# A change to a kernel

A Trainium2 kernel in Tile. Each change is traced through the code before it is run; then its result is given, and at the end why.

## The inputs

From the reference program:

~~~python
kernel_name = 'mk_gnn_preln_d2_gnn_r8_15b216'
~~~

The reference program's inputs, by name, type and shape:

~~~text
x: float32 [12500, 128]
src: int32 [400000]
dst: int32 [400000]
edge_attr_64: float32 [400000, 64]
edge_type_8: int32 [400000]
edge_weight1: float32 [400000, 1]
L0_gnn_We1: float32 [320, 32]
L0_gnn_be1: float32 [32]
L0_gnn_We2: float32 [32, 128]
L0_gnn_be2: float32 [128]
L0_gnn_Wn1: float32 [256, 64]
L0_gnn_bn1: float32 [64]
L0_gnn_Wn2: float32 [64, 128]
L0_gnn_bn2: float32 [128]
L1_gnn_W: float32 [8, 128, 128]
L1_gnn_b: float32 [8, 128]
~~~

## The kernel

This version passes the check below.

~~~python
from contextlib import ExitStack
import concourse.bass as bass
import concourse.tile as tile
from concourse import mybir
from concourse.bass import ds
from concourse._compat import with_exitstack
F32 = mybir.dt.float32
F32R = mybir.dt.float32r
BF16 = mybir.dt.bfloat16
I32 = mybir.dt.int32
AF = mybir.ActivationFunctionType
OP = mybir.AluOpType
AX = mybir.AxisListType
ENG = mybir.EngineType
PSUM = bass.MemoryType.PSUM
DRAM = bass.MemoryType.DRAM
P = 128
D = 128
DE = 64
R = 8
N = 12500
E = 400000
EPS = 1e-5
NJ = -(-N // P)
NP = P * NJ
GJ = 7
CT = 8
CE = CT * P
SC = 3
ST = SC * CT
NT = -(-E // P)
NC = -(-E // CE)
NS = -(-NC // SC)
NSP = NS + NS % 2
NCP = NSP * SC
NTP = NCP * CT
CR = next(i for i in range(P, 0, -1) if NCP % i == 0)
CQ = NCP // CR
WB = 42
WR = 3 * WB
T0 = 12 * CT
NONE = 16384
LAG = 60
X1 = "x1"
LEAST = [(N * s * SC * CE) // E - LAG for s in range(NS)]
@with_exitstack
def gnn_kernel(
    ctx: ExitStack,
    tc: tile.TileContext,
    x: bass.AP,
    src: bass.AP,
    dst_t: bass.AP,
    et: bass.AP,
    ew: bass.AP,
    dst_c: bass.AP,
    dst_s: bass.AP,
    ea: bass.AP,
    we1: bass.AP,
    be1: bass.AP,
    we2: bass.AP,
    be2: bass.AP,
    wn1: bass.AP,
    bn1: bass.AP,
    wn2: bass.AP,
    bn2: bass.AP,
    w: bass.AP,
    b: bass.AP,
    eye: bass.AP,
    iota: bass.AP,
    nodes: bass.AP,
    least: bass.AP,
    out: bass.AP,
):
    nc = tc.nc
    const = ctx.enter_context(tc.tile_pool(name="const", bufs=1))
    dram = ctx.enter_context(tc.tile_pool(name="dram", bufs=1, space=DRAM))
    tab_a = dram.tile([NP, 32], F32, name="tab_a")
    tab_cb = dram.tile([NP * 3, 96], BF16, name="tab_cb")
    agg0_d = dram.tile([NP + P, D], F32, name="agg0_d")
    x1_d = dram.tile([NP + P, D], F32, name="x1_d")
    agg_d = dram.tile([NP + P, D], F32, name="agg_d")
    tab_h = dram.tile([NP + P, R * D], F32, name="tab_h")
    rel_d = dram.tile([NCP, CE], BF16, name="rel_d")
    ends_d = dram.tile([2, NCP], F32, name="ends_d")
    span_d = dram.tile([1, NSP], F32, name="span_d")
    ident = const.tile([P, P], F32, name="ident")
    w_node = const.tile([P, P], F32, name="w_node")
    eps_t = const.tile([P, 1], F32, name="eps_t")
    nc.vector.memset(eps_t, EPS)
    src0 = const.tile([P, T0], I32, name="src0")
    src_sb = const.tile([P, NTP], I32, name="src_sb")
    iota_f = const.tile([P, P], F32, name="iota_f")
    nid = const.tile([WR, 1], F32, name="nid")
    nid_b = const.tile([WR, CE], BF16, name="nid_b")
    w_ea = const.tile([P, 64], F32, name="w_ea")
    w_e2 = const.tile([P, 4, D], F32, name="w_e2")
    w_msg = const.tile([P, 64], F32, name="w_msg")
    w_n2 = const.tile([P, 2 * D], F32, name="w_n2")
    b_e1 = const.tile([P, 1], F32, name="b_e1")
    b_e2 = const.tile([P, 1], F32, name="b_e2")
    b_n1 = const.tile([P, 1], F32, name="b_n1")
    b_n2 = const.tile([P, D], F32, name="b_n2")
    w_f = const.tile([P, R * D], F32, name="w_f")
    b_f = const.tile([P, R * D], F32, name="b_f")
    ew_sb = const.tile([P, NTP], F32, name="ew_sb")
    hidx_sb = const.tile([P, NTP], I32, name="hidx_sb")
    rel_t = const.tile([P, NTP], F32, name="rel_t")
    rel_s = const.tile([P, NTP], F32, name="rel_s")
    cidx = const.tile([1, NCP], I32, name="cidx")
    span = const.tile([1, NSP], I32, name="span")
    reach = const.tile([1, NSP], I32, name="reach")
    bad = const.tile([1, 1], I32, name="bad")
    base = const.tile([P, NSP], F32, name="base")
    gpool = ctx.enter_context(tc.tile_pool(name="gather", bufs=1))
    x_g = x[0:NP, :].rearrange("(p j) d -> p j d", j=NJ)
    a_g = tab_a.rearrange("(p j) d -> p j d", j=NJ)
    cb_g = tab_cb.rearrange("(p j q) d -> p j (q d)", j=NJ, q=3)
    groups, g = [], 0
    while g < NJ:
        n = min(GJ if g else 4, NJ - g)
        groups.append((g, n))
        g += n
    def zero(pool, table):
        zeros = pool.tile([P, 4, D], F32, name="zeros", bufs=1)
        nc.vector.memset(zeros, 0.0)
        rows = table.rearrange("(p j) d -> p j d", p=P)
        for g in range(0, NJ + 1, 4):
            n = min(4, NJ + 1 - g)
            nc.sync.dma_start(rows[:, g:g + n, :], zeros[:, :n, :])
        return zeros
    kept = tc.tile_pool(name="n0k", bufs=1)
    keep = kept.__enter__()
    with tc.tile_pool(name="n0", bufs=2) as pool, \
            tc.tile_pool(name="n0_ps", bufs=4, space=PSUM) as psum:
        warm = pool.tile([P, 1], F32, name="warm")
        nc.scalar.activation(warm, eps_t, AF.Sqrt)
        xs = []
        for i, (g, n) in enumerate(groups):
            xg = pool.tile([P, GJ, D], F32, name="xg", bufs=7)
            nc.sync.dma_start(xg[:, :n, :], x_g[:, g:g + n, :])
            xs.append(xg)
            if i == 0:
                nc.scalar.dma_start(ident, eye)
                nc.scalar.dma_start(w_node[:, 0:32], we1[0:D, :])
                nc.scalar.dma_start(w_node[:, 32:96], wn1[0:D, :])
                nc.scalar.dma_start(w_node[:, 96:128], we1[D:2 * D, :])
        nc.sync.dma_start(src0, src[:, 0:T0])
        acbs, xms, quads = [], [], []
        DVE_CENTRES = (0, len(groups) - 2, len(groups) - 1)
        def products():
            i, q, m, hT = quads.pop(0)
            (acb, rs), (g, n) = acbs[i], groups[i]
            pn = psum.tile([P, 4, P], F32, name="pn")
            for j in range(m):
                nc.tensor.matmul(pn[:, j, :], hT[:, j, :], w_node, start=True, stop=True)
            if i > len(groups) // 2 and q % 8:
                nc.vector.tensor_copy(acb[:, q:q + m, :], pn[:, :m, :])
            else:
                nc.scalar.copy(acb[:, q:q + m, :], pn[:, :m, :])
            if q + m == n:
                at = pool.tile([P, GJ, 32], F32, name="at")
                nc.vector.tensor_tensor(at[:, :n, :], acb[:, :, 0:32],
                                        rs[:, :, None].to_broadcast([P, n, 32]), op=OP.mult)
                nc.sync.dma_start(a_g[:, g:g + n, :], at[:, :n, :])
        def turned(i):
            n = groups[i][1]
            for q in range(0, n, 4):
                m = min(4, n - q)
                pt = psum.tile([P, 4, P], F32, name="pt")
                for j in range(m):
                    nc.tensor.transpose(pt[:, j, :], xms[i][:, q + j, :], ident)
                hT = pool.tile([P, 4, P], F32, name="hT", bufs=4)
                nc.scalar.activation(hT[:, :m, :], pt[:, :m, :], AF.Relu)
                quads.append((i, q, m, hT))
                if len(quads) > 2:
                    products()
        for i, (xg, (g, n)) in enumerate(zip(xs, groups)):
            if i % 4 == 0:
                g0 = g
                st = pool.tile([P, 4 * GJ, 6], F32, name="st")
                rs = keep.tile([P, 4 * GJ], F32, name=f"rs{g}")
            k = g - g0
            for j in range(n):
                nc.vector.bn_stats(st[:, k + j, :], xg[:, j, :])
            mean = pool.tile([P, GJ], F32, name="mean", bufs=4)
            nc.vector.tensor_add(mean[:, :n], st[:, k:k + n, 1], st[:, k:k + n, 4])
            nc.vector.tensor_scalar(mean[:, :n], mean[:, :n], 0.5, None, op0=OP.mult)
            xm = pool.tile([P, GJ, D], F32, name="xm", bufs=6)
            eng = nc.vector if i in DVE_CENTRES else nc.gpsimd
            eng.tensor_tensor(xm[:, :n, :], xg[:, :n, :],
                              mean[:, :n, None].to_broadcast([P, n, D]), op=OP.subtract)
            if i % 4 == 3 or i == len(groups) - 1:
                m = k + n
                dm = pool.tile([P, 4 * GJ], F32, name="dm")
                nc.vector.tensor_sub(dm[:, :m], st[:, :m, 1], st[:, :m, 4])
                var = pool.tile([P, 4 * GJ], F32, name="var")
                nc.vector.tensor_add(var[:, :m], st[:, :m, 2], st[:, :m, 5])
                sq = pool.tile([P, 4 * GJ], F32, name="sq")
                nc.vector.scalar_tensor_tensor(sq[:, :m], dm[:, :m], 0.25 * D, dm[:, :m],
                                               op0=OP.mult, op1=OP.mult)
                nc.vector.tensor_add(var[:, :m], var[:, :m], sq[:, :m])
                sd = pool.tile([P, 4 * GJ], F32, name="sd")
                nc.scalar.activation(sd[:, :m], var[:, :m], AF.Sqrt, bias=eps_t, scale=1.0 / D)
                nc.vector.reciprocal(rs[:, :m], sd[:, :m])
            acb = keep.tile([P, n, P], F32, name=f"acb{g}")
            acbs.append((acb, rs[:, k:k + n]))
            xms.append(xm)
            if i >= 3:
                turned(i - 3)
        for i in range(max(0, len(groups) - 3), len(groups)):
            turned(i)
        while quads:
            products()
    with tc.tile_pool(name="n1", bufs=2) as pool:
        nc.sync.dma_start(src_sb, src)
        nc.scalar.dma_start(iota_f, iota)
        nc.scalar.dma_start(nid, nodes)
        nc.vector.tensor_copy(nid_b, nid.to_broadcast([WR, CE]))
        nc.vector.memset(w_ea, 0.0)
        nc.vector.memset(w_e2, 0.0)
        nc.vector.memset(w_n2, 0.0)
        for i in range(2):
            nc.scalar.dma_start(w_ea[64 * i:64 * i + 64, 32 * i:32 * i + 32],
                                we1[2 * D:2 * D + DE, :])
            nc.scalar.dma_start(w_n2[64 * i:64 * i + 64, D * i:D * i + D], wn2)
            nc.scalar.dma_start(b_n1[64 * i:64 * i + 64, :], bn1)
        for i in range(4):
            nc.scalar.dma_start(w_e2[32 * i:32 * i + 32, i, :], we2)
            nc.scalar.dma_start(b_e1[32 * i:32 * i + 32, :], be1)
        nc.scalar.dma_start(w_msg, wn1[D:2 * D, :])
        nc.scalar.dma_start(b_e2, be2)
        nc.scalar.dma_start(b_n2, bn2.to_broadcast([P, D]))
        rows = pool.tile([CR, CQ, CE], I32, name="rows", bufs=1)
        nc.sync.dma_start(rows, dst_c.rearrange("(s c) e -> s c e", c=CQ))
        lo = pool.tile([CR, CQ], F32, name="lo", bufs=1)
        hi = pool.tile([CR, CQ], F32, name="hi", bufs=1)
        nc.vector.tensor_reduce(lo, rows, AX.X, OP.min)
        nc.sync.dma_start(ends_d[0:1, :].rearrange("o (s c) -> (o s) c", c=CQ), lo)
        rel = pool.tile([CR, CQ, CE], BF16, name="rel", bufs=1)
        nc.vector.tensor_sub(rel, rows, lo[:, :, None].to_broadcast([CR, CQ, CE]))
        nc.sync.dma_start(rel_d.rearrange("(s c) e -> s c e", c=CQ), rel)
        nc.vector.scalar_tensor_tensor(rows, rows, float(N), rows, op0=OP.is_lt, op1=OP.mult)
        nc.vector.tensor_reduce(hi, rows, AX.X, OP.max)
        nc.sync.dma_start(ends_d[1:2, :].rearrange("o (s c) -> (o s) c", c=CQ), hi)
        for (acb, rs), (g, n) in zip(acbs, groups):
            cb = pool.tile([P, GJ, 96], F32, name="cb")
            nc.vector.tensor_tensor(cb[:, :n, :], acb[:, :, 32:128],
                                    rs[:, :, None].to_broadcast([P, n, 96]), op=OP.mult)
            cs = pool.tile([P, GJ, 3, 96], BF16, name="cs")
            nc.scalar.copy(cs[:, :n, 0, :], cb[:, :n, :])
            nc.vector.tensor_sub(cb[:, :n, :], cb[:, :n, :], cs[:, :n, 0, :])
            nc.scalar.copy(cs[:, :n, 1, :], cb[:, :n, :])
            nc.vector.tensor_sub(cs[:, :n, 2, :], cb[:, :n, :], cs[:, :n, 1, :])
            nc.sync.dma_start(cb_g[:, g:g + n, :],
                              cs[:, :n, :, :].rearrange("p j q d -> p j (q d)"))
        los = pool.tile([1, NCP], F32, name="los", bufs=1)
        his = pool.tile([1, NCP], F32, name="his", bufs=1)
        nc.sync.dma_start(los, ends_d[0:1, :])
        nc.sync.dma_start(his, ends_d[1:2, :])
        slo = pool.tile([1, NSP], F32, name="slo", bufs=1)
        shi = pool.tile([1, NSP], F32, name="shi", bufs=1)
        nc.vector.tensor_scalar(cidx, los, 3.0, None, op0=OP.mult)
        nc.vector.tensor_reduce(slo, los.rearrange("o (s c) -> o s c", c=SC), AX.X, OP.min)
        nc.vector.tensor_reduce(shi, his.rearrange("o (s c) -> o s c", c=SC), AX.X, OP.max)
        nc.vector.tensor_copy(span, slo)
        nc.sync.dma_start(span_d, slo)
        nc.sync.dma_start(base, span_d.to_broadcast([P, NSP]))
        nc.sync.dma_start(rel_s.bitcast(I32), dst_s)
        nc.vector.tensor_sub(rel_s.rearrange("p (s t) -> p s t", t=ST),
                             rel_s.bitcast(I32).rearrange("p (s t) -> p s t", t=ST),
                             base[:, :, None].to_broadcast([P, NSP, ST]))
        zero(pool, agg0_d)
        v1 = pool.tile([1, NCP], F32, name="v1", bufs=1)
        vs = pool.tile([1, 3], F32, name="vs", bufs=1)
        nc.vector.scalar_tensor_tensor(v1, his, 1.0 - WB, los, op0=OP.add, op1=OP.subtract)
        nc.vector.tensor_reduce(vs[:, 0:1], v1[:, :NC], AX.X, OP.max)
        v2 = pool.tile([1, NSP], F32, name="v2", bufs=1)
        nc.vector.tensor_sub(v2, shi, slo)
        nc.vector.tensor_scalar(reach, v2, 1.0, None, op0=OP.add)
        nc.vector.tensor_scalar(v2, v2, 1.0 - P, None, op0=OP.add)
        nc.vector.tensor_reduce(vs[:, 1:2], v2[:, :NS], AX.X, OP.max)
        v3 = pool.tile([1, NS], F32, name="v3", bufs=1)
        nc.sync.dma_start(v3, least)
        nc.vector.tensor_sub(v3, v3, slo[:, :NS])
        nc.vector.tensor_reduce(vs[:, 2:3], v3, AX.X, OP.max)
        vm = pool.tile([1, 1], F32, name="vm", bufs=1)
        nc.vector.tensor_reduce(vm, vs, AX.X, OP.max)
        nc.vector.tensor_scalar(bad, vm, 0.0, None, op0=OP.is_gt)
    kept.__exit__(None, None, None)
    def gather_a(idx):
        gb = gpool.tile([P, CT, 32], F32, name="gb", bufs=16)
        for t in range(CT):
            nc.gpsimd.indirect_dma_start(
                out=gb[:, t, :], out_offset=None, in_=tab_a,
                in_offset=bass.IndirectOffsetOnAxis(ap=idx(t), axis=0))
        return gb
    class Edges:
        def __init__(self, pool, psum):
            self.pool, self.psum = pool, psum
        def load(self, c, row):
            self.eat = self.pool.tile([P, 512], F32, name="eat", bufs=5)
            nc.sync.dma_start(self.eat, ea[ds(c, 1), :, :].rearrange("o k e -> (o k) e"))
            self.win = self.pool.tile([WR, 96], BF16, name="win", bufs=8)
            nc.sync.dma_start(self.win, tab_cb[ds(row, WR), :])
        def load_rel(self, c):
            self.relb = self.pool.tile([WR, CE], BF16, name="relb", bufs=4)
            nc.sync.dma_start(self.relb, rel_d[c:c + 1, :].to_broadcast([WR, CE]))
        def ends_T(self):
            self.ohT = self.pool.tile([WR, CE], BF16, name="ohT", bufs=4)
            nc.vector.tensor_tensor(self.ohT, self.relb, nid_b, op=OP.is_equal)
        def ends_T_of(self, c, node):
            dstb = self.pool.tile([WR, CE], I32, name="dstb")
            nc.sync.dma_start(dstb, dst_c[ds(c, 1), :].to_broadcast([WR, CE]))
            self.ohT = self.pool.tile([WR, CE], BF16, name="ohT", bufs=4)
            nc.vector.tensor_scalar(self.ohT, dstb, node, None, op0=OP.is_equal)
        def first(self, gb):
            agT = self.pool.tile([P, 256], F32, name="agT", bufs=2)
            nc.vector.transpose(agT, gb.rearrange("p t f -> p (t f)"))
            pre = self.psum.tile([P, 256], F32, name="pre")
            for i in range(2):
                nc.tensor.matmul(pre[64 * i:64 * i + 64, :], w_ea,
                                 self.eat[:, 256 * i:256 * i + 256], start=True, stop=False)
            for a in range(4):
                nc.tensor.matmul(pre[32 * a:32 * a + 32, :], self.win[:, 64:96],
                                 self.ohT[:, 256 * a:256 * a + 256], start=False, stop=True)
            z = self.pool.tile([P, 256], F32, name="z", bufs=2)
            nc.vector.tensor_add(z, pre, agT)
            self.h1 = self.pool.tile([P, 256], F32, name="h1", bufs=2)
            nc.scalar.activation(self.h1, z, AF.Relu, bias=b_e1)
        def second(self):
            self.em = []
            for h in range(2):
                pm = self.psum.tile([P, 512], F32, name=f"pm{h}")
                for i in range(2):
                    a = 2 * h + i
                    nc.tensor.matmul(pm[:, 256 * i:256 * i + 256], w_e2[:, a, :], self.h1,
                                     start=True, stop=True)
                em = self.pool.tile([P, 512], F32, name=f"em{h}", bufs=2)
                nc.scalar.activation(em, pm, AF.Relu, bias=b_e2)
                self.em.append(em)
        def third(self):
            u = self.psum.tile([P, 512], F32, name="u")
            for h in range(2):
                nc.tensor.matmul(u[64 * h:64 * h + 64, :], self.win[:, 0:64],
                                 self.ohT[:, 512 * h:512 * h + 512], start=True, stop=False)
            for h in range(2):
                nc.tensor.matmul(u[64 * h:64 * h + 64, :], w_msg, self.em[h],
                                 start=False, stop=True)
            self.h2 = self.pool.tile([P, 512], F32, name="h2", bufs=2)
            nc.scalar.activation(self.h2, u, AF.Relu, bias=b_n1)
        def fourth(self):
            self.nm = self.pool.tile([P, CT, 2, D], F32R, name="nm", bufs=2)
            pq = [self.psum.tile([P, 4, D], F32, name=f"pq{k}") for k in range(2)]
            for k in range(2):
                for i in range(2):
                    nc.tensor.matmul(pq[k][:, 2 * i:2 * i + 2, :],
                                     self.h2[:, P * (2 * k + i):P * (2 * k + i) + P], w_n2,
                                     start=True, stop=True)
                v = self.pool.tile([P, 4, D], F32, name="v", bufs=3)
                nc.vector.tensor_add(v, pq[k], b_n2[:, None, :].to_broadcast([P, 4, D]))
                nm = self.nm[:, 4 * k:4 * k + 4, :, :]
                nc.scalar.activation(nm[:, :, 0, :], v, AF.Relu)
                nc.vector.scalar_tensor_tensor(nm[:, :, 1, :], v, 0.0, nm[:, :, 0, :],
                                               op0=OP.max, op1=OP.subtract)
        def ends(self, rel):
            self.oh = self.pool.tile([P, CT, P], F32R, name="oh", bufs=2)
            nc.vector.tensor_tensor(self.oh, iota_f[:, None, :].to_broadcast([P, CT, P]),
                                    rel[:, :, None].to_broadcast([P, CT, P]), op=OP.is_equal)
        def fifth(self, acc, start, stop):
            for i in range(CT):
                nc.tensor.matmul(acc, self.oh[:, i, :],
                                 self.nm[:, i, :, :].rearrange("p q d -> p (q d)"),
                                 start=(start and i == 0), stop=(stop and i == CT - 1))
    def window0(pool, row, n):
        aw = pool.tile([P, D], F32, name="aw0", bufs=2)
        nc.sync.dma_start(aw[:n, :], agg0_d[ds(row, n), :])
        return aw
    def add0(pool, aw, acc, n):
        a2 = pool.tile([P, D], F32, name="a20", bufs=2)
        nc.vector.tensor_add(a2[:n, :], aw[:n, :], acc[:n, 0:D])
        nc.vector.tensor_add(a2[:n, :], a2[:n, :], acc[:n, D:2 * D])
        return a2
    def norm(pool, xt):
        st = pool.tile([P, 6], F32, name="st1")
        nc.vector.bn_stats(st, xt)
        mv = pool.tile([P, 2], F32, name="mv1")
        nc.vector.bn_aggr(mv, st)
        sd = pool.tile([P, 1], F32, name="sd1")
        nc.scalar.activation(sd, mv[:, 1:2], AF.Sqrt, bias=eps_t)
        rs = pool.tile([P, 1], F32, name="rs1")
        nc.vector.reciprocal(rs, sd)
        t = pool.tile([P, D], F32, name="t1")
        nc.vector.tensor_scalar(t, xt, mv[:, 0:1], rs, op0=OP.subtract, op1=OP.mult)
        return t
    def first_x(pool, row):
        xt = pool.tile([P, D], F32, name="xt")
        nc.sync.dma_start(xt, x[ds(row, P), :])
        t = norm(pool, xt)
        x0 = pool.tile([P, D], F32, name="x0")
        nc.vector.scalar_tensor_tensor(x0, t, 0.0, xt, op0=OP.max, op1=OP.add)
        return x0
    def rows_h(pool, psum, row, x0, aw):
        x1 = pool.tile([P, D], F32, name="x1")
        nc.vector.tensor_add(x1, x0, aw)
        nc.sync.dma_start(x1_d[ds(row, P), :], x1)
        nc.sync.dma_start(out[ds(row, P), :], x1)
        t = norm(pool, x1)
        yield X1
        pt = psum.tile([P, 512], F32, name="ph")
        nc.tensor.transpose(pt[:, 0:P], t, ident)
        hT = pool.tile([P, P], F32, name="hT1")
        nc.scalar.activation(hT, pt[:, 0:P], AF.Relu)
        ht = pool.tile([P, R * D], F32, name="ht1")
        for k in range(0, R * D, 512):
            yield
            ph = psum.tile([P, 512], F32, name="ph")
            nc.tensor.matmul(ph, hT, w_f[:, k:k + 512], start=True, stop=True)
            nc.vector.tensor_add(ht[:, k:k + 512], ph, b_f[:, k:k + 512])
            nc.sync.dma_start(tab_h[ds(row, P), k:k + 512], ht[:, k:k + 512])
    def table_h(pool, psum, row):
        x0 = first_x(pool, row)
        aw = pool.tile([P, D], F32, name="aw1")
        nc.sync.dma_start(aw, agg0_d[ds(row, P), :])
        yield
        yield from rows_h(pool, psum, row, x0, aw)
    with tc.tile_pool(name="e0", bufs=2) as pool, \
            tc.tile_pool(name="e0_ps", bufs=1, space=PSUM) as psum:
        chunks, accs, work = {}, {}, []
        queued = []
        def tables(upto):
            while len(queued) < upto:
                work.append((table_h(pool, psum, len(queued) * P), []))
                queued.append(work[-1])
        def step():
            make, said = work[0]
            try:
                said.append(next(make))
            except StopIteration:
                work.pop(0)
        def load(c):
            e = Edges(pool, psum)
            row = nc.values_load(cidx[0:1, c:c + 1], engines=[ENG.SP], min_val=0,
                                 max_val=3 * (N - 1),
                                 skip_runtime_bounds_check_because="a chunk's least dst is a node")
            e.load_rel(c)
            e.load(c, nc.s_assert_within(
                row, 0, 3 * (NP - WB), skip_runtime_bounds_check_because="WB < NP - N"))
            chunks[c] = e
        def prepare():
            nc.sync.dma_start(w_f.rearrange("i (r o) -> i r o", r=R), w.rearrange("r i o -> i r o"))
            nc.sync.dma_start(b_f, b.to_broadcast([P, R * D]))
            yield
            nc.sync.dma_start(hidx_sb, et)
            nc.vector.scalar_tensor_tensor(hidx_sb, src_sb, float(R), hidx_sb,
                                           op0=OP.mult, op1=OP.add)
            yield
            nc.sync.dma_start(rel_t.bitcast(I32), dst_t)
            nc.vector.tensor_sub(rel_t.rearrange("p (s t) -> p s t", t=ST),
                                 rel_t.bitcast(I32).rearrange("p (s t) -> p s t", t=ST),
                                 base[:, :, None].to_broadcast([P, NSP, ST]))
            yield
            nc.sync.dma_start(ew_sb, ew)
            zeros = zero(pool, agg_d)
            nc.sync.dma_start(x1_d[NP:NP + P, :], zeros[:, 0, :])
        def sum_up(c):
            s, k = divmod(c, SC)
            if k == 0:
                row = nc.values_load(
                    span[0:1, s:s + 1], engines=[ENG.SP], min_val=0, max_val=N - 1,
                    skip_runtime_bounds_check_because="a span's least dst is a node")
                x0 = first_x(pool, row) if s == NS - 1 else None
                accs[s] = row, window0(pool, row, P), x0, psum.tile([P, 2 * D], F32, name="acc")
            row, aw, x0, acc = accs[s]
            stop = k == SC - 1 or c == NC - 1
            chunks.pop(c).fifth(acc, k == 0, stop)
            if not stop:
                return
            a2 = add0(pool, aw, acc, P)
            if s < NS - 1:
                nc.sync.dma_start(agg0_d[ds(row, P), :], a2)
                tables(NJ if s == NS - 2 else max(0, LEAST[s + 1] // P))
                return
            for make, said in work:
                while X1 not in said:
                    said.append(next(make))
            last = rows_h(pool, psum, row, x0, a2)
            next(last)
            while work:
                step()
            for _ in last:
                pass
        work.append((prepare(), []))
        AHEAD = 3
        for i in range(-AHEAD, NC + 1):
            if 0 <= i + AHEAD < NC:
                load(i + AHEAD)
            new, old = 0 <= i < NC, 0 <= i - 1 < NC
            if old and i == NC - 1:
                chunks[i - 1].fourth()
                chunks[i - 1].ends(rel_s[:, (i - 1) * CT:i * CT])
                sum_up(i - 1)
                old = False
            if new:
                chunks[i].ends_T()
                gb = gather_a(lambda t: (src0 if i * CT < T0 else src_sb)[
                    :, i * CT + t:i * CT + t + 1])
                chunks[i].first(gb)
            if old:
                chunks[i - 1].fourth()
                chunks[i - 1].ends(rel_s[:, (i - 1) * CT:i * CT])
            if new:
                chunks[i].second()
            if old:
                sum_up(i - 1)
            if new:
                chunks[i].third()
            for _ in range(2):
                if work and i > 4:
                    step()
    tab_hr = tab_h[0:NP, :].rearrange("n (r o) -> (n r) o", r=R)
    def gather_h(pool, idx):
        hg = pool.tile([P, D], F32, name="hg", bufs=24)
        nc.gpsimd.indirect_dma_start(
            out=hg, out_offset=None, in_=tab_hr,
            in_offset=bass.IndirectOffsetOnAxis(ap=idx, axis=0))
        return hg
    def sums(pool, iota_p, acc, hg, rel, ew_t, start, stop):
        oh = pool.tile([P, P], F32, name="oh1", bufs=4)
        nc.vector.tensor_scalar(oh, iota_p, rel, ew_t, op0=OP.is_equal, op1=OP.mult)
        nc.tensor.matmul(acc, oh, hg, start=start, stop=stop)
    def add_out(pool, acc, row):
        aw = pool.tile([P, D], F32, name="aw")
        nc.sync.dma_start(aw, agg_d[ds(row, P), :])
        xw = pool.tile([P, D], F32, name="xw1")
        nc.sync.dma_start(xw, x1_d[ds(row, P), :])
        a2 = pool.tile([P, D], F32, name="a2")
        nc.vector.tensor_add(a2, aw, acc)
        nc.sync.dma_start(agg_d[ds(row, P), :], a2)
        o = pool.tile([P, D], F32, name="o")
        nc.vector.scalar_tensor_tensor(o, a2, 0.0, xw, op0=OP.max, op1=OP.add)
        nc.sync.dma_start(out[ds(row, P), :], o)
    with tc.tile_pool(name="e1", bufs=2) as pool, \
            tc.tile_pool(name="e1_io", bufs=1, space=PSUM) as iop, \
            tc.tile_pool(name="e1_acc", bufs=2, space=PSUM) as accp:
        iota_p = iop.tile([P, P], F32, name="iota_p")
        nc.scalar.copy(iota_p, iota_f)
        for s in range(NS):
            row = nc.values_load(
                span[0:1, s:s + 1], engines=[ENG.SP], min_val=0, max_val=N - 1,
                skip_runtime_bounds_check_because="a span's least dst is a node")
            acc = accp.tile([P, D], F32, name="acc1")
            t1 = min(NT, (s + 1) * ST)
            for t in range(s * ST, t1):
                hg = gather_h(pool, hidx_sb[:, t:t + 1])
                sums(pool, iota_p, acc, hg, rel_t[:, t:t + 1], ew_sb[:, t:t + 1],
                     t == s * ST, t == t1 - 1)
            add_out(pool, acc, row)
    def windows(step, layer):
        with tc.For_i(0, NS, 1) as s:
            far = nc.values_load(
                reach[0:1, ds(s, 1)], min_val=1, max_val=N,
                skip_runtime_bounds_check_because="a span's dst are nodes")
            least_dst = nc.values_load(
                span[0:1, ds(s, 1)], engines=[ENG.SP], min_val=0, max_val=N - 1,
                skip_runtime_bounds_check_because="a span's least dst is a node")
            body = layer(s)
            with tc.For_i(0, far, step) as off:
                body(nc.s_assert_within(
                    least_dst + off, 0, N - 1,
                    skip_runtime_bounds_check_because="a window starts no later than a dst"))
    def span_of(pool, s, name, v, dtype):
        c = pool.tile([P, ST], dtype, name=name)
        nc.vector.tensor_copy(c, v[:, ds(s * ST, ST)])
        return c
    def again():
        with tc.tile_pool(name="g0", bufs=1) as pool:
            zero(pool, agg0_d)
            zero(pool, agg_d)
        with tc.tile_pool(name="g1", bufs=2) as pool, \
                tc.tile_pool(name="g1_ps", bufs=1, space=PSUM) as psum:
            def layer0(s):
                srci = span_of(pool, s, "srci", src_sb, I32)
                rel = span_of(pool, s, "rel0", rel_s, F32)
                node = pool.tile([WR, 1], F32, name="node")
                nc.vector.tensor_add(node, nid, base[0:WR, ds(s, 1)])
                def body(row):
                    acc = psum.tile([P, 2 * D], F32, name="acc")
                    for k in range(SC):
                        c = s * SC + k
                        e = Edges(pool, psum)
                        e.load(c, row * 3)
                        e.ends_T_of(c, node)
                        e.first(gather_a(lambda t: srci[:, k * CT + t:k * CT + t + 1]))
                        e.second()
                        e.third()
                        e.fourth()
                        e.ends(rel[:, k * CT:(k + 1) * CT])
                        e.fifth(acc, k == 0, k == SC - 1)
                    a2 = add0(pool, window0(pool, row, WB), acc, WB)
                    nc.sync.dma_start(agg0_d[ds(row, WB), :], a2[:WB, :])
                    nc.vector.tensor_scalar(node, node, float(WB), None, op0=OP.add)
                    nc.vector.tensor_scalar(rel, rel, -float(WB), None, op0=OP.add)
                return body
            windows(WB, layer0)
            with tc.For_i(0, NP, P) as row:
                for _ in table_h(pool, psum, row):
                    pass
        with tc.tile_pool(name="g2", bufs=2) as pool, \
                tc.tile_pool(name="g2_acc", bufs=2, space=PSUM) as accp:
            def layer1(s):
                hidx = span_of(pool, s, "hidx", hidx_sb, I32)
                ews = span_of(pool, s, "ews", ew_sb, F32)
                rel = span_of(pool, s, "rel1", rel_t, F32)
                def body(row):
                    acc = accp.tile([P, D], F32, name="acc1")
                    for t in range(ST):
                        sums(pool, iota_f, acc, gather_h(pool, hidx[:, t:t + 1]),
                             rel[:, t:t + 1], ews[:, t:t + 1], t == 0, t == ST - 1)
                    add_out(pool, acc, row)
                    nc.vector.tensor_scalar(rel, rel, -float(P), None, op0=OP.add)
                return body
            windows(P, layer1)
    flag = nc.values_load(bad[0:1, 0:1], min_val=0, max_val=1,
                          skip_runtime_bounds_check_because="it is 0 or 1")
    with tc.If(flag > 0):
        again()
def arrays_of(a):
    import numpy as np
    def pad(v, n, fill):
        p = np.full((n,) + v.shape[1:], fill, v.dtype)
        p[:len(v)] = v
        return p
    def by_tile(v):
        return v.reshape(NTP, P).T
    n = NTP * P
    src = pad(a["src"], n, 0)
    dst = pad(a["dst"], n, NONE)
    et = pad(a["edge_type_8"], n, 0)
    ew = pad(a["edge_weight1"].reshape(-1), n, 0)
    ea = pad(a["edge_attr_64"], NS * SC * CE, 0)
    g = {k[7:]: v for k, v in a.items() if k.startswith("L0_gnn_")}
    given = {
        "x": pad(a["x"], NP + P, 0),
        "src": by_tile(src),
        "dst_t": by_tile(dst),
        "et": by_tile(et),
        "ew": by_tile(ew),
        "dst_c": dst.reshape(NCP, CT, 4, 32).transpose(0, 2, 1, 3).reshape(NCP, CE),
        "dst_s": dst.reshape(NCP, 2, 4, 2, 2, 32).transpose(2, 5, 0, 4, 1, 3).reshape(P, NTP),
        "ea": ea.reshape(NS * SC, CT, 2, 2, 32, DE).transpose(0, 3, 5, 2, 1, 4)
                .reshape(NS * SC, P, 512),
        "we1": g["We1"],
        "be1": g["be1"].reshape(-1, 1),
        "we2": g["We2"],
        "be2": g["be2"].reshape(-1, 1),
        "wn1": g["Wn1"],
        "bn1": g["bn1"].reshape(-1, 1),
        "wn2": g["Wn2"],
        "bn2": g["bn2"].reshape(1, -1),
        "w": a["L1_gnn_W"],
        "b": a["L1_gnn_b"].reshape(1, -1),
        "eye": np.eye(P, dtype=np.float32),
        "iota": np.tile(np.arange(P, dtype=np.float32), (P, 1)),
        "nodes": (np.arange(WR) // 3).astype(np.float32).reshape(-1, 1),
        "least": np.asarray(LEAST, np.float32).reshape(1, -1),
    }
    return {f"in_{k}": np.ascontiguousarray(v) for k, v in given.items()}
def kernel(**inputs):
    import numpy as np
    import concourse.bacc as bacc
    from concourse.bass_utils import run_bass_kernel_spmd
    arrays = arrays_of({k: np.asarray(v) for k, v in inputs.items()})
    nc = bacc.Bacc("TRN2", target_bir_lowering=False, num_devices=1)
    args = [nc.dram_tensor(name, v.shape, mybir.dt.from_np(v.dtype), kind="ExternalInput").ap()
            for name, v in arrays.items()]
    args.append(nc.dram_tensor("out_0", (NP + P, D), F32, kind="ExternalOutput").ap())
    with tile.TileContext(nc) as tc:
        gnn_kernel(tc, *args)
    r = run_bass_kernel_spmd(nc, [arrays], core_ids=[0])
    return r.results[0]["out_0"][:N]
~~~

## The check

Each version is built for the chip and then run in the instruction-level simulator with its race detector on. The run must end, and the outputs must be finite and agree with the reference within bounds. A version can fail by a data race, a semaphore race, a deadlock, NaN or inf, wrong values, a read of memory that it has not written, or a refusal by the build. The simulator fills memory that was never written with NaN and refuses most reads of bytes that still belong to an earlier tile. Tile gives a tile its slot at its first write; tiles of one tag take their slots in the order in which the code first writes them, while other ready work may be reordered; a deadlock over slots is found when the kernel is built.

## Change 1, to the kernel above

~~~diff
--- before.py
+++ after.py
@@ -41,7 +41,7 @@
 T0 = 12 * CT
 NONE = 16384
 LAG = 60
-X1 = "x1"
+DONE = "done"
 LEAST = [(N * s * SC * CE) // E - LAG for s in range(NS)]
 @with_exitstack
 def gnn_kernel(
@@ -72,6 +72,20 @@
     out: bass.AP,
 ):
     nc = tc.nc
+    block = nc.cur_bb
+    queues = {}
+    def traced():
+        return len(block.bb.instructions)
+    def in_order(start, *engines):
+        for i in block.bb.instructions[start:]:
+            if i.engine in engines:
+                if i.engine in queues:
+                    tc.add_manual_dep(
+                        i, queues[i.engine].name,
+                        mybir.DependencyInfo(mybir.DependencyClass.NoSync,
+                                             mybir.DependencyReason.DATA), reason="in order")
+                queues[i.engine] = i
+    start = traced()
     const = ctx.enter_context(tc.tile_pool(name="const", bufs=1))
     dram = ctx.enter_context(tc.tile_pool(name="dram", bufs=1, space=DRAM))
     tab_a = dram.tile([NP, 32], F32, name="tab_a")
@@ -120,14 +134,12 @@
         n = min(GJ if g else 4, NJ - g)
         groups.append((g, n))
         g += n
-    def zero(pool, table):
-        zeros = pool.tile([P, 4, D], F32, name="zeros", bufs=1)
-        nc.vector.memset(zeros, 0.0)
+    def zero(zeros, table):
         rows = table.rearrange("(p j) d -> p j d", p=P)
         for g in range(0, NJ + 1, 4):
             n = min(4, NJ + 1 - g)
             nc.sync.dma_start(rows[:, g:g + n, :], zeros[:, :n, :])
-        return zeros
+            yield
     kept = tc.tile_pool(name="n0k", bufs=1)
     keep = kept.__enter__()
     with tc.tile_pool(name="n0", bufs=2) as pool, \
@@ -212,7 +224,6 @@
         while quads:
             products()
     with tc.tile_pool(name="n1", bufs=2) as pool:
-        nc.sync.dma_start(src_sb, src)
         nc.scalar.dma_start(iota_f, iota)
         nc.scalar.dma_start(nid, nodes)
         nc.vector.tensor_copy(nid_b, nid.to_broadcast([WR, CE]))
@@ -269,7 +280,11 @@
         nc.vector.tensor_sub(rel_s.rearrange("p (s t) -> p s t", t=ST),
                              rel_s.bitcast(I32).rearrange("p (s t) -> p s t", t=ST),
                              base[:, :, None].to_broadcast([P, NSP, ST]))
-        zero(pool, agg0_d)
+        nc.sync.dma_start(src_sb, src)
+        zeros = pool.tile([P, 4, D], F32, name="zeros", bufs=1)
+        nc.vector.memset(zeros, 0.0)
+        for _ in zero(zeros, agg0_d):
+            pass
         v1 = pool.tile([1, NCP], F32, name="v1", bufs=1)
         vs = pool.tile([1, 3], F32, name="vs", bufs=1)
         nc.vector.scalar_tensor_tensor(v1, his, 1.0 - WB, los, op0=OP.add, op1=OP.subtract)
@@ -287,6 +302,7 @@
         nc.vector.tensor_reduce(vm, vs, AX.X, OP.max)
         nc.vector.tensor_scalar(bad, vm, 0.0, None, op0=OP.is_gt)
     kept.__exit__(None, None, None)
+    in_order(start, ENG.SP)
     def gather_a(idx):
         gb = gpool.tile([P, CT, 32], F32, name="gb", bufs=16)
         for t in range(CT):
@@ -350,16 +366,19 @@
             nc.scalar.activation(self.h2, u, AF.Relu, bias=b_n1)
         def fourth(self):
             self.nm = self.pool.tile([P, CT, 2, D], F32R, name="nm", bufs=2)
-            pq = [self.psum.tile([P, 4, D], F32, name=f"pq{k}") for k in range(2)]
+            vs = []
             for k in range(2):
+                pq = self.psum.tile([P, 4, D], F32, name=f"pq{k}")
                 for i in range(2):
-                    nc.tensor.matmul(pq[k][:, 2 * i:2 * i + 2, :],
+                    nc.tensor.matmul(pq[:, 2 * i:2 * i + 2, :],
                                      self.h2[:, P * (2 * k + i):P * (2 * k + i) + P], w_n2,
                                      start=True, stop=True)
-                v = self.pool.tile([P, 4, D], F32, name="v", bufs=3)
-                nc.vector.tensor_add(v, pq[k], b_n2[:, None, :].to_broadcast([P, 4, D]))
+                v = self.pool.tile([P, 4, D], F32, name="v", bufs=2)
+                nc.vector.tensor_add(v, pq, b_n2[:, None, :].to_broadcast([P, 4, D]))
+                nc.scalar.activation(self.nm[:, 4 * k:4 * k + 4, 0, :], v, AF.Relu)
+                vs.append(v)
+            for k, v in enumerate(vs):
                 nm = self.nm[:, 4 * k:4 * k + 4, :, :]
-                nc.scalar.activation(nm[:, :, 0, :], v, AF.Relu)
                 nc.vector.scalar_tensor_tensor(nm[:, :, 1, :], v, 0.0, nm[:, :, 0, :],
                                                op0=OP.max, op1=OP.subtract)
         def ends(self, rel):
@@ -380,63 +399,83 @@
         nc.vector.tensor_add(a2[:n, :], aw[:n, :], acc[:n, 0:D])
         nc.vector.tensor_add(a2[:n, :], a2[:n, :], acc[:n, D:2 * D])
         return a2
-    def norm(pool, xt):
-        st = pool.tile([P, 6], F32, name="st1")
+    def deviation(pool, xt):
+        st = pool.tile([P, 6], F32, name="st1", bufs=3)
         nc.vector.bn_stats(st, xt)
-        mv = pool.tile([P, 2], F32, name="mv1")
+        mv = pool.tile([P, 2], F32, name="mv1", bufs=3)
         nc.vector.bn_aggr(mv, st)
-        sd = pool.tile([P, 1], F32, name="sd1")
+        sd = pool.tile([P, 1], F32, name="sd1", bufs=3)
         nc.scalar.activation(sd, mv[:, 1:2], AF.Sqrt, bias=eps_t)
-        rs = pool.tile([P, 1], F32, name="rs1")
+        return mv, sd
+    def normed(pool, xt, mv, sd):
+        rs = pool.tile([P, 1], F32, name="rs1", bufs=3)
         nc.vector.reciprocal(rs, sd)
-        t = pool.tile([P, D], F32, name="t1")
+        t = pool.tile([P, D], F32, name="t1", bufs=3)
         nc.vector.tensor_scalar(t, xt, mv[:, 0:1], rs, op0=OP.subtract, op1=OP.mult)
         return t
-    def first_x(pool, row):
-        xt = pool.tile([P, D], F32, name="xt")
-        nc.sync.dma_start(xt, x[ds(row, P), :])
-        t = norm(pool, xt)
+    def plus_normed(pool, xt, mv, sd):
         x0 = pool.tile([P, D], F32, name="x0")
-        nc.vector.scalar_tensor_tensor(x0, t, 0.0, xt, op0=OP.max, op1=OP.add)
+        nc.vector.scalar_tensor_tensor(x0, normed(pool, xt, mv, sd), 0.0, xt,
+                                       op0=OP.max, op1=OP.add)
         return x0
-    def rows_h(pool, psum, row, x0, aw):
-        x1 = pool.tile([P, D], F32, name="x1")
+    def rows_h(pool, psum, row, x0, aw, banks):
+        x1 = pool.tile([P, D], F32, name="x1", bufs=3)
         nc.vector.tensor_add(x1, x0, aw)
         nc.sync.dma_start(x1_d[ds(row, P), :], x1)
         nc.sync.dma_start(out[ds(row, P), :], x1)
-        t = norm(pool, x1)
-        yield X1
-        pt = psum.tile([P, 512], F32, name="ph")
+        mv, sd = deviation(pool, x1)
+        yield
+        t = normed(pool, x1, mv, sd)
+        yield
+        pt = psum.tile([P, 512], F32, name=banks[0])
         nc.tensor.transpose(pt[:, 0:P], t, ident)
-        hT = pool.tile([P, P], F32, name="hT1")
+        hT = pool.tile([P, P], F32, name="hT1", bufs=3)
         nc.scalar.activation(hT, pt[:, 0:P], AF.Relu)
-        ht = pool.tile([P, R * D], F32, name="ht1")
-        for k in range(0, R * D, 512):
+        ht = pool.tile([P, R * D], F32, name="ht1", bufs=3)
+        phs = [None, None]
+        for k in range(3):
             yield
-            ph = psum.tile([P, 512], F32, name="ph")
-            nc.tensor.matmul(ph, hT, w_f[:, k:k + 512], start=True, stop=True)
-            nc.vector.tensor_add(ht[:, k:k + 512], ph, b_f[:, k:k + 512])
-            nc.sync.dma_start(tab_h[ds(row, P), k:k + 512], ht[:, k:k + 512])
-    def table_h(pool, psum, row):
-        x0 = first_x(pool, row)
+            if k:
+                cols = slice(512 * (k - 1), 512 * k)
+                nc.vector.tensor_add(ht[:, cols], phs[k - 1], b_f[:, cols])
+                nc.sync.dma_start(tab_h[ds(row, P), cols], ht[:, cols])
+            if k < 2:
+                phs[k] = psum.tile([P, 512], F32, name=banks[1 + k])
+                nc.tensor.matmul(phs[k], hT, w_f[:, 512 * k:512 * k + 512], start=True, stop=True)
+    def table_h(pool, psum, row, banks=("ph", "ph", "ph")):
+        xt = pool.tile([P, D], F32, name="xt")
+        nc.sync.dma_start(xt, x[ds(row, P), :])
         aw = pool.tile([P, D], F32, name="aw1")
         nc.sync.dma_start(aw, agg0_d[ds(row, P), :])
         yield
-        yield from rows_h(pool, psum, row, x0, aw)
+        mv, sd = deviation(pool, xt)
+        yield
+        x0 = plus_normed(pool, xt, mv, sd)
+        yield from rows_h(pool, psum, row, x0, aw, banks)
     with tc.tile_pool(name="e0", bufs=2) as pool, \
             tc.tile_pool(name="e0_ps", bufs=1, space=PSUM) as psum:
+        start = traced()
         chunks, accs, work = {}, {}, []
-        queued = []
+        waiting = []
+        active = []
+        begun = 0
         def tables(upto):
-            while len(queued) < upto:
-                work.append((table_h(pool, psum, len(queued) * P), []))
-                queued.append(work[-1])
-        def step():
-            make, said = work[0]
-            try:
-                said.append(next(make))
-            except StopIteration:
-                work.pop(0)
+            first = begun + len(waiting)
+            waiting.extend(range(first, upto))
+        def start_one(banks=("ph", "ph", "ph")):
+            nonlocal begun
+            active.append([table_h(pool, psum, waiting.pop(0) * P, banks), 0])
+            begun += 1
+            go_on(active[-1])
+        def go_on(one):
+            one[1] += 1
+            if next(one[0], DONE) is DONE:
+                active.remove(one)
+        def node_steps():
+            for one in list(active):
+                go_on(one)
+            if waiting and (not active or active[-1][1] > (3 if len(waiting) > 1 else 4)):
+                start_one()
         def load(c):
             e = Edges(pool, psum)
             row = nc.values_load(cidx[0:1, c:c + 1], engines=[ENG.SP], min_val=0,
@@ -447,28 +486,35 @@
                 row, 0, 3 * (NP - WB), skip_runtime_bounds_check_because="WB < NP - N"))
             chunks[c] = e
         def prepare():
+            zeros = pool.tile([P, 4, D], F32, name="zeros", bufs=1)
+            nc.vector.memset(zeros, 0.0)
             nc.sync.dma_start(w_f.rearrange("i (r o) -> i r o", r=R), w.rearrange("r i o -> i r o"))
             nc.sync.dma_start(b_f, b.to_broadcast([P, R * D]))
             yield
             nc.sync.dma_start(hidx_sb, et)
+            yield
+            nc.sync.dma_start(rel_t.bitcast(I32), dst_t)
+            yield
+            nc.sync.dma_start(ew_sb, ew)
             nc.vector.scalar_tensor_tensor(hidx_sb, src_sb, float(R), hidx_sb,
                                            op0=OP.mult, op1=OP.add)
             yield
-            nc.sync.dma_start(rel_t.bitcast(I32), dst_t)
             nc.vector.tensor_sub(rel_t.rearrange("p (s t) -> p s t", t=ST),
                                  rel_t.bitcast(I32).rearrange("p (s t) -> p s t", t=ST),
                                  base[:, :, None].to_broadcast([P, NSP, ST]))
-            yield
-            nc.sync.dma_start(ew_sb, ew)
-            zeros = zero(pool, agg_d)
             nc.sync.dma_start(x1_d[NP:NP + P, :], zeros[:, 0, :])
+            yield from zero(zeros, agg_d)
         def sum_up(c):
             s, k = divmod(c, SC)
             if k == 0:
                 row = nc.values_load(
                     span[0:1, s:s + 1], engines=[ENG.SP], min_val=0, max_val=N - 1,
                     skip_runtime_bounds_check_because="a span's least dst is a node")
-                x0 = first_x(pool, row) if s == NS - 1 else None
+                x0 = None
+                if s == NS - 1:
+                    xt = pool.tile([P, D], F32, name="xt")
+                    nc.sync.dma_start(xt, x[ds(row, P), :])
+                    x0 = plus_normed(pool, xt, *deviation(pool, xt))
                 accs[s] = row, window0(pool, row, P), x0, psum.tile([P, 2 * D], F32, name="acc")
             row, aw, x0, acc = accs[s]
             stop = k == SC - 1 or c == NC - 1
@@ -479,44 +525,56 @@
             if s < NS - 1:
                 nc.sync.dma_start(agg0_d[ds(row, P), :], a2)
                 tables(NJ if s == NS - 2 else max(0, LEAST[s + 1] // P))
-                return
-            for make, said in work:
-                while X1 not in said:
-                    said.append(next(make))
-            last = rows_h(pool, psum, row, x0, a2)
-            next(last)
-            while work:
-                step()
-            for _ in last:
-                pass
-        work.append((prepare(), []))
+            else:
+                active.insert(0, [rows_h(pool, psum, row, x0, a2, ("pre", "pq0", "pq1")), 0])
+                while active:
+                    for one in list(active):
+                        go_on(one)
+        def fourth(c):
+            chunks[c].fourth()
+        def ends_T(c):
+            if c < NC:
+                chunks[c].ends_T()
+        prepared = prepare()
         AHEAD = 3
         for i in range(-AHEAD, NC + 1):
             if 0 <= i + AHEAD < NC:
                 load(i + AHEAD)
-            new, old = 0 <= i < NC, 0 <= i - 1 < NC
-            if old and i == NC - 1:
-                chunks[i - 1].fourth()
-                chunks[i - 1].ends(rel_s[:, (i - 1) * CT:i * CT])
+            if i < 0:
+                continue
+            new, old = i < NC, 0 < i
+            if i == 0:
+                ends_T(0)
+            if i == NC - 1:
+                fourth(i - 1)
                 sum_up(i - 1)
                 old = False
+                spare = [("ph", "pm0", "pm1"), ("u", "ph", "pm0")]
+                while waiting:
+                    start_one(spare.pop(0))
             if new:
-                chunks[i].ends_T()
                 gb = gather_a(lambda t: (src0 if i * CT < T0 else src_sb)[
                     :, i * CT + t:i * CT + t + 1])
                 chunks[i].first(gb)
             if old:
-                chunks[i - 1].fourth()
-                chunks[i - 1].ends(rel_s[:, (i - 1) * CT:i * CT])
+                fourth(i - 1)
             if new:
                 chunks[i].second()
+                ends_T(i + 1)
+                chunks[i].ends(rel_s[:, i * CT:(i + 1) * CT])
+            if i == NC - 1:
+                for one in active:
+                    while one[1] < 4:
+                        go_on(one)
             if old:
                 sum_up(i - 1)
             if new:
                 chunks[i].third()
-            for _ in range(2):
-                if work and i > 4:
-                    step()
+            if i < NC - 1:
+                node_steps()
+            if i > 4:
+                next(prepared, None)
+        in_order(start, ENG.SP, ENG.DVE, ENG.Activation, ENG.PE)
     tab_hr = tab_h[0:NP, :].rearrange("n (r o) -> (n r) o", r=R)
     def gather_h(pool, idx):
         hg = pool.tile([P, D], F32, name="hg", bufs=24)
@@ -574,8 +632,11 @@
         return c
     def again():
         with tc.tile_pool(name="g0", bufs=1) as pool:
-            zero(pool, agg0_d)
-            zero(pool, agg_d)
+            zeros = pool.tile([P, 4, D], F32, name="zeros")
+            nc.vector.memset(zeros, 0.0)
+            for table in (agg0_d, agg_d):
+                for _ in zero(zeros, table):
+                    pass
         with tc.tile_pool(name="g1", bufs=2) as pool, \
                 tc.tile_pool(name="g1_ps", bufs=1, space=PSUM) as psum:
             def layer0(s):
~~~

### Trace

1. Inventory of the diff, in order.
   - `X1` becomes `DONE`.
   - `traced` and `in_order` add NoSync edges that chain each instruction of an engine to its predecessor in trace order.
   - `zero` becomes a generator over a given zeros tile.
   - The `src_sb` load moves after `rel_s`, and the first part gets `in_order(start, ENG.SP)`.
   - `fourth` uses tag `v` with bufs=2 and delays the two `nm[:, :, 1, :]` writes.
   - `norm` splits into `deviation` and `normed`; tags `st1`, `mv1`, `sd1`, `rs1`, `t1`, `x1`, `hT1`, `ht1` get bufs=3, while `xt`, `x0` and `aw1` stay at 2.
   - `rows_h` takes PSUM tags in `banks`.
   - `active`/`waiting` replace `work`, and `prepare` is split finer.
   - `ends` and `ends_T` move earlier. The tail uses spare banks.
   - e0 is chained on SP, DVE, Activation and PE. `again` gets its own zeros tile.

2. Does moving `src_sb` starve an early reader? Gathers use `src0` while `i * CT < 96`, so chunks 0 to 11. The `src_sb` load is still traced in n1, ahead of e0, and `prepare` reads it at a later trip. Every byte has a writer first.

3. PSUM tags in e0: pre, pm0, pm1, u, pq0, pq1, acc, ph, each with one bank, 8 in all. `banks` reuses these names. `[P, 512]` F32 is 2 KiB, so tag `pre` still fits one bank.

4. Does `v` with bufs=2 block? `v0` and `v1` are written, then both second-half operations read them, all before the next `fourth`. DVE order is add v0, add v1, stt 0, stt 1; each add needs only its own matmuls. No cycle.

5. `oh` has bufs=2. `ends(i)` is traced before `fifth(i-1)`, so oh(i) and oh(i-1) are live, while oh(i-2) was read in trip i-1. `ends_T(i+1)` reads relb(i+1), loaded at trip i-2; ohT(i-3) was last read in `third(i-3)`. Both close.

6. Steps of a table generator, by count: 1 loads xt and aw; 2 `deviation`; 3 `plus_normed`, x1, its stores, `deviation`; 4 `t = normed(...)`; 5 transpose of t into banks[0], hT; 6 matmul into banks[1]; 7 add from it and matmul into banks[2]; 8 last add and DONE. In a middle stretch a new table starts when the newest is at 4 or 5. With offset 3 the older reaches 8, traced first, as the younger reaches 5, so single-slot `ph` works there.

7. Constants for the tail: NC = 391, NS = 131, NJ = 98, LEAST[s] = 96s - 60. Span 127 ends with chunk 383 at trip 384: LEAST[128] = 12228, 12228 // 128 = 95, adding table 94. Span 128 ends at trip 387: LEAST[129] = 12324, // 128 = 96, adding table 95. Span 129 ends with chunk 389 at trip 390: `tables(NJ)` adds 96 and 97.

8. Starts before that: spans 123, 124 and 125 add tables 91, 92, 93 at trips 372, 375, 378. With one waiting, a start needs the newest at 5, giving 372, 376, 380, and table 94 at 384. Table 94 has count 6 after trip 389. Table 95 sees 94 at 4 on trip 387 and at 5 on trip 388, so it starts at 388 and has count 2 after 389. `spare` has two entries for exactly tables 96 and 97.

9. Trip 390 starts 96 and 97 at count 1. Three xt tiles (95, 96, 97) meet bufs=2. Is that a cycle? The SP load of xt97 waits for step 3 of table 95 on DVE; its inputs xt95 and aw95 were loaded at trip 388, and the DVE work before it needs no later SP load. It drains.

10. Then `while one[1] < 4: go_on(one)` takes 95, 96 and 97 each to count 4. Each leaves its step-4 `t` unread until its step-5 transpose. Tag `t1` has bufs=3, so all three slots are held. The temporary t of each step 3 is read at once by x0, so exactly three remain. `if i < NC - 1` stops further node steps.

11. Trip 391 runs `fourth(390)` and `sum_up(390)`. 390 = 130 * 3, so k == 0 and s == NS - 1. The line `x0 = plus_normed(pool, xt, *deviation(pool, xt))` calls `normed`, which writes a fourth `t1` tile on DVE. Can a slot free up? Only a step-5 transpose of 95, 96 or 97 frees one, and those are traced in the later `while active` loop.

12. Tracing those transposes: PE order is fifth(390), then the first round. `active` is last, 94, 95, 96, 97. Table 94 goes 6 to 7: DVE `tensor_add(ht..., phs[0], ...)`, then its second matmul into `ph`. That matmul needs the only `ph` slot, held by phs[0] until that add. PE transpose 95 follows and also needs `ph`; 96 and 97 are behind it on PE, so even 97's `u` bank cannot help.

13. Could DVE issue table 94's add ahead of the fourth `t1` write? `in_order(start, ENG.SP, ENG.DVE, ENG.Activation, ENG.PE)` chains DVE in trace order, and that add is traced after it. So: `t1` write waits for a transpose; the transpose is behind table 94's matmul; that matmul waits for table 94's add; the add is queued behind the `t1` write. The circle is closed.

14. Does a small error in start trips alter this? Table 95 cannot start before 387, so it is always below 4 before the forced steps. Table 94 cannot start before 384. At count 5 instead, its next matmul fills `ph` and transpose 95 still waits for an add behind the `t1` write. The circle survives.

15. Remaining: x1_d and out writes of table 97 (step 3) are traced before those of the last window; its tab_h writes come in rounds 3 and 4, against rounds 5 and 6. Order is right. `again` writes zeros before use.

16. Ranking: the data orders close, while the slot circle over `t1` and `ph` under the forced engine order holds on every schedule. The forecast is a deadlock over slots found when the kernel is built.

Verdict before the run: it deadlocks (chance of passing: 6 in 100).

### Result

The version deadlocked.

~~~text
DeadlockException: Deadlock detected!
Tile ph_42109 (needed by I-42110, InstMatmult from kernel.py::444) is waiting for a slot of tag 'ph' (without tag= or offset=, a tile's tag is its name) of pool 'e0_ps' (bufs=1); all of that tag's slots are held by ph_41879.
Tile t1_42080 (needed by I-42081, InstTensorScalarPtr from kernel.py::414) is waiting for a slot of tag 't1' (without tag= or offset=, a tile's tag is its name) of pool 'e0' (bufs=3); all of that tag's slots are held by t1_41990, t1_42016, t1_42042.
If the tiles on a line above must be live at the same time, raise bufs= for their tag or give some of them another tag.
  line 738, in kernel: with tile.TileContext(nc) as tc:
~~~

## Trying a fix

Steps 10 to 13 found this: t1_41990, t1_42016 and t1_42042 belong to tables 95 to 97, t1_42080 to the last window, and ph_42109 waits behind ph_41879 of table 94. A repair must supply a fourth `t1` slot; retagging only the temporary would block the last window's own `t`.

~~~diff
--- before.py
+++ after.py
@@ -411,5 +411,5 @@
         rs = pool.tile([P, 1], F32, name="rs1", bufs=3)
         nc.vector.reciprocal(rs, sd)
-        t = pool.tile([P, D], F32, name="t1", bufs=3)
+        t = pool.tile([P, D], F32, name="t1", bufs=4)
         nc.vector.tensor_scalar(t, xt, mv[:, 0:1], rs, op0=OP.subtract, op1=OP.mult)
         return t
~~~

The fourth slot serves the last window's temporary, is freed by `x0`, then holds its second `t` while 95 to 97 wait. DVE thus reaches table 94's adds, which free `ph`; later rounds drain, `hT1` and `ht1` included. The slot costs 512 bytes a partition; constants, gathers and e0 total about 199,000 of about 212,800. A hidden race or later slot circle remains possible, but the recount shows none. Chance of passing: 86 in 100.

The patched version passed the check.

The run confirms that four `t1` slots let the build order the tail and that the outputs pass; the patched version was not run on a chip. It does not test the claim that retagging only the temporary would block. It shows that a fourth slot is enough; the forecast's "must" goes further than that, since another traced order, such as table 94 traced to its end before the last window's `plus_normed`, would also break this circle. The patch cures the fault and adds no order. It gives up only 512 bytes a partition and no part of the change. The totals in the forecast are recounted from the code, not reported by the run.

## Why change 1 failed

The rule comes from the message and the code: a tag needs at least one slot more than it has tiles whose last reader can run, with the engines chained, only after the next write of that tag. At the tail `t1` has three such tiles and the last window adds one more.

In the kernel before the change DVE and PE were not chained, and `first_x` was traced before the queued tables were pushed to `X1`.

On a chip. The build stops while the instructions are being ordered, so no program exists and nothing reaches a chip.

The trace in hindsight. The forecast was right, by the right cause. Steps 10 to 13 decided it. A recount gives NC = 391, NS = 131, LEAST[128] = 12228, LEAST[129] = 12324, table 94 at count 6 and table 95 at count 2 after trip 389, as steps 7 and 8 have it. Step 9's claim that three `xt` tiles drain through two slots is borne out: the patched version keeps two and passes. Step 14's variants were not run.

To carry over. When a change interleaves several generators and also chains each engine in traced order, count the tiles of each tag still unread at each new write of that tag, the tail included, and check that no engine's next new tile waits for a reader that is queued behind that same engine's later work.
